# A change to a kernel

A Trainium2 kernel in raw Bass. Each change is traced through the code before it is run; then its result is given, and at the end why.

## The inputs

From the reference program:

~~~python
kernel_name = 'mk_adj_resnorm_d1_adj_r2_c26ffe'
_drawn_inputs = setup_inputs
def setup_inputs(seed: int=0):
    np.random.seed(seed)
    _w = jnp.asarray
    def _rec_inputs():
        import jax
        import jax.numpy as jnp
        _gk = jax.random.key(seed)
        x = 7.22e-05 + 1 * jax.random.normal(jax.random.fold_in(_gk, 1), (128, 64, 512), jnp.float32)
        _a = jax.random.bernoulli(jax.random.fold_in(_gk, 2), 0.125, (128, 64, 64))
        _a = jnp.logical_or(_a, jnp.eye(64, dtype=bool))
        adj = _a.astype(jnp.int32)
        return (x, adj)
    x, adj = _rec_inputs()
    def _L0_gnn_setup():
        import jax, jax.numpy as jnp
        import numpy as np
        import math
        D_MODEL = 512
        N_HEADS = 16
        D_HEAD = D_MODEL // N_HEADS
        B, S = (4, 1024)
        key = jax.random.key(seed)
        ks = jax.random.split(key, 10)
        x = jax.random.normal(ks[0], (B, S, D_MODEL), dtype=jnp.float32)
        mask = jax.random.randint(ks[1], (B, S, S), 0, 2, dtype=jnp.int32)
        eye = jnp.eye(S, dtype=jnp.int32)[None]
        mask = jnp.maximum(mask, eye)
        std = 1.0 / math.sqrt(D_MODEL)
        Wq = jax.random.normal(ks[2], (D_MODEL, D_MODEL), dtype=jnp.float32) * std
        Wk = jax.random.normal(ks[3], (D_MODEL, D_MODEL), dtype=jnp.float32) * std
        Wv = jax.random.normal(ks[4], (D_MODEL, D_MODEL), dtype=jnp.float32) * std
        Wo = jax.random.normal(ks[5], (D_MODEL, D_MODEL), dtype=jnp.float32) * std
        bq = jnp.zeros((D_MODEL,), dtype=jnp.float32)
        bk = jnp.zeros((D_MODEL,), dtype=jnp.float32)
        bv = jnp.zeros((D_MODEL,), dtype=jnp.float32)
        bo = jnp.zeros((D_MODEL,), dtype=jnp.float32)
        return {'x': x, 'mask': mask, 'Wq': Wq, 'bq': bq, 'Wk': Wk, 'bk': bk, 'Wv': Wv, 'bv': bv, 'Wo': Wo, 'bo': bo}
    _L0_gnn_all = _L0_gnn_setup()
    _L0_gnn_in = {k: v for k, v in _L0_gnn_all.items() if k in ('Wq', 'bq', 'Wk', 'bk', 'Wv', 'bv', 'Wo', 'bo')}
    del _L0_gnn_all
    return {'x': x, 'adj': adj, 'L0_gnn_Wq': _L0_gnn_in['Wq'], 'L0_gnn_bq': _L0_gnn_in['bq'], 'L0_gnn_Wk': _L0_gnn_in['Wk'], 'L0_gnn_bk': _L0_gnn_in['bk'], 'L0_gnn_Wv': _L0_gnn_in['Wv'], 'L0_gnn_bv': _L0_gnn_in['bv'], 'L0_gnn_Wo': _L0_gnn_in['Wo'], 'L0_gnn_bo': _L0_gnn_in['bo']}
def setup_inputs(seed=0):
    import zlib
    import numpy as np
    out = dict(_drawn_inputs(seed))
    spreads = {'L0_gnn_bq': (0.0, 0.1),
     'L0_gnn_bk': (0.0, 0.1),
     'L0_gnn_bv': (0.0, 0.1),
     'L0_gnn_bo': (0.0, 0.1)}
    factors = {}
    for name, (base, spread) in spreads.items():
        noise = np.random.default_rng([zlib.crc32(name.encode()), seed]).standard_normal(out[name].shape)
        drawn = base * np.exp(spread * noise) if base else spread * noise
        out[name] = jnp.asarray(drawn.astype(out[name].dtype))
    for name, factor in factors.items():
        out[name] = (out[name] * factor).astype(out[name].dtype)
    return out
~~~

## The kernel

This version passes the check below.

~~~python
from contextlib import ExitStack
import concourse.bass as bass
from concourse import mybir
F32 = mybir.dt.float32
F32R = mybir.dt.float32r
I32 = mybir.dt.int32
ALU = mybir.AluOpType
ACT = mybir.ActivationFunctionType
AX_X = mybir.AxisListType.X
P = 128
GRAPHS, NODES, D = 128, 64, 512
HEADS = 16
DH = D // HEADS
KC = D // P
HC = P // DH
SQ = 32
TILES = GRAPHS * NODES // P
GT = 4
GROUPS = TILES // GT
SCALE = float(DH) ** -0.5
EPS = 1e-5
MASKED = -3.0e38
DMA = 16
LOOP = 2 * GT
PEELED = 3
START = [("k", 0), ("q", 2), ("k", 1), ("q", 3), ("k", 2), ("k", 3)]
LAST = TILES - GT
UNITS = {LAST - 4: (0, 1), LAST - 3: (2,), LAST - 2: (3,), LAST - 1: (4, 5), LAST: (6,), LAST + 1: (7,)}
V_SHARED = LAST - GT + 1
WARM_START, WARM_PT, WARM_LAST_PT, WARM_LAST_OT = 9, 20, 12, 3
def wait_for(eng, sem, count):
    if not isinstance(count, int) or count > 0:
        eng.wait_ge(sem, count)
def attention_kernel(nc, xt_dram, x_dram, adj_dram, w_dram, b_dram, out_dram):
    ctx = ExitStack()
    with ctx:
        def sb(name, shape, dt=F32):
            return ctx.enter_context(nc.sbuf_tensor(name, shape, dt))
        def sem(name):
            return ctx.enter_context(nc.semaphore(name))
        w_hi = [sb(f"w{n}_hi", [P, KC, D], F32R) for n in "qkvo"]
        w_lo = [sb(f"w{n}_lo", [P, KC, D], F32R) for n in "qkvo"]
        x_raw = sb("x_raw", [P, 2, KC, D])
        x_hi = sb("x_hi", [P, 2, KC, D], F32R)
        x_lo = sb("x_lo", [P, 2, KC, D], F32R)
        qt = sb("qt", [P, 2, KC, D])
        kt = sb("kt", [P, 2, KC, D])
        kt_diag = sb("kt_diag", [P, KC, 2, HC, NODES])
        v = sb("v", [P, 2, D])
        row = sb("row", [P, 4, D])
        soft = sb("soft", [P, 2, HEADS * NODES])
        pt = sb("pt", [P, HEADS, P])
        ot_hi = sb("ot_hi", [P, KC, P], F32R)
        ot_lo = sb("ot_lo", [P, KC, P], F32R)
        adj = sb("adj", [P, GT, NODES], I32)
        bias = sb("bias", [P, 2, GT, NODES])
        bq = sb("bq", [P, KC])
        bk = sb("bk", [P, KC])
        bv = sb("bv", [P, D])
        bo = sb("bo", [P, D])
        top = sb("top", [P, 2, HEADS])
        total = sb("total", [P, 2, HEADS])
        inverse = sb("inverse", [P, 2, HEADS])
        stats = sb("stats", [P, 2, 6])
        moments = sb("moments", [P, 2, 2])
        shifted = sb("shifted", [P, 2, 1])
        rstd = sb("rstd", [P, 2, 1])
        eps = sb("eps", [P, 1])
        minus_half = sb("minus_half", [P, 1])
        psum_s = ctx.enter_context(nc.psum_tensor("psum_s", [P, 2, 2, D], F32))
        psum_ot = ctx.enter_context(nc.psum_tensor("psum_ot", [P, D], F32))
        psum_y = ctx.enter_context(nc.psum_tensor("psum_y", [P, D], F32))
        psum_v = ctx.enter_context(nc.psum_tensor("psum_v", [P, D], F32))
        psum_k = ctx.enter_context(nc.psum_tensor("psum_k", [P, D], F32))
        def y_bank(c):
            return {TILES - 2: psum_k, TILES - 1: psum_v}.get(c, psum_y)[:, :]
        wq_in = [sem(f"wq_in{n}") for n in range(KC)]
        wk_in = [sem(f"wk_in{n}") for n in range(KC)]
        x0_in = [sem(f"x0_in{n}") for n in range(KC)]
        w_in = {2: sem("wv_in"), 3: sem("wo_in")}
        b_in = sem("b_in")
        x_in = [sem("x_in0"), sem("x_in1")]
        adj_in = sem("adj_in")
        row_in = [sem(f"row_in{n}") for n in range(4)]
        stored = [sem(f"stored{n}") for n in range(4)]
        w_hi_done = sem("w_hi_done")
        w_lo_done = sem("w_lo_done")
        const_done, warm_done = sem("const_done"), sem("warm_done")
        x_hi_done = sem("x_hi_done")
        x_lo_done = sem("x_lo_done")
        q_proj, k_proj = sem("q_proj"), sem("k_proj")
        q_done, k_done = sem("q_done"), sem("k_done")
        bias_done = sem("bias_done")
        v_proj, v_done = sem("v_proj"), sem("v_done")
        v_copied = sem("v_copied")
        first_spread = sem("first_spread")
        spread_done = sem("spread_done")
        zeroed = sem("zeroed")
        scored = sem("scored")
        masked = sem("masked")
        topped = sem("topped")
        centred = sem("centred")
        exped = sem("exped")
        summed = sem("summed")
        inverted = sem("inverted")
        normed = sem("normed")
        squares_done = sem("squares_done")
        pt_done = sem("pt_done")
        mixed = sem("mixed")
        ot_hi_done = sem("ot_hi_done")
        ot_lo_done = sem("ot_lo_done")
        y_proj = sem("y_proj")
        row_biased = sem("row_biased")
        row_added = sem("row_added")
        row_stats = sem("row_stats")
        row_moments = sem("row_moments")
        row_shifted = sem("row_shifted")
        row_rstd = sem("row_rstd")
        row_done = sem("row_done")
        pe_went_on, dve_went_on, pool_went_on = sem("pe_went_on"), sem("dve_went_on"), sem("pool_went_on")
        w_raw = [qt[:, 1], kt[:, 1], row[:, :, :], soft[:, :, :].rearrange("p a (c n) -> p (a c) n", n=D)]
        def by_head(ap):
            return ap.rearrange("p (h k) -> p h k", k=NODES)
        def run_slots(eng, slot):
            for c in range(GT):
                slot(0, c)
            with eng.Fori(0, (GROUPS - 1 - PEELED) // 2) as i:
                for c in range(GT, GT + LOOP):
                    slot(i, c)
            for c in range(TILES - PEELED * GT, TILES + 3):
                slot(0, c)
        def norm(eng, ops, i, c):
            eng.wait_ge(inverted, 8 * i + c + 1)
            ops.tensor_tensor(by_head(soft[:, c % 2, :]), by_head(soft[:, c % 2, :]),
                              inverse[:, c % 2, :].unsqueeze(2).to_broadcast([P, HEADS, NODES]),
                              ALU.mult).then_inc(normed, 1)
        def spread(copy, c, r, chunks):
            f, t = slice(r * DH, (r + 1) * DH), c % GT
            return copy(kt_diag[f, chunks, :, r, :],
                        kt[f, c // GT % 2, chunks, t * P:(t + 1) * P].rearrange("p c (g k) -> p c g k", g=2))
        block = ctx.enter_context(nc.Block())
        @block.sync
        def _(sp):
            def load_x(i, c):
                g, buf = 2 * i + c // GT, c // GT % 2
                sp.dma_start(x_raw[:, buf], xt_dram[g]).then_inc(x_in[buf], DMA)
            def load_adj(i, c):
                sp.dma_start(adj[:, :, :], adj_dram[2 * i + c // GT]).then_inc(adj_in, DMA)
            def load_row(i, c):
                if c >= 4:
                    sp.wait_ge(stored[c % 4], DMA * (2 * i + c // 4))
                sp.dma_start(row[:, c % 4], x_dram[8 * i + c]).then_inc(row_in[c % 4], DMA)
            for kc in range(KC):
                sp.dma_start(w_raw[0][:, kc, :], w_dram[0][:, kc, :]).then_inc(wq_in[kc], DMA)
                sp.dma_start(x_raw[:, 0, kc, :], xt_dram[0, :, kc, :]).then_inc(x0_in[kc], DMA)
            for kc in range(KC):
                sp.dma_start(w_raw[1][:, kc, :], w_dram[1][:, kc, :]).then_inc(wk_in[kc], DMA)
            for dst, src in zip((bq, bk, bv, bo), b_dram):
                sp.dma_start(dst[:, :], src).then_inc(b_in, DMA)
            sp.dma_start(w_raw[2], w_dram[2]).then_inc(w_in[2], DMA)
            load_adj(0, 0)
            load_x(0, GT)
            sp.dma_start(w_raw[3], w_dram[3]).then_inc(w_in[3], DMA)
            sp.wait_ge(x_hi_done, KC)
            sp.wait_ge(x_lo_done, KC)
            load_x(0, 2 * GT)
            sp.wait_ge(w_hi_done, 3 * KC)
            sp.wait_ge(w_lo_done, 3 * KC)
            def slot(i, c):
                T = 8 * i + c
                if c % GT == 0 and c < TILES - GT:
                    sp.wait_ge(bias_done, 2 * i + c // GT + 1)
                    load_adj(i, c + GT)
                if c % GT == 0 and c < TILES - 3 * GT:
                    sp.wait_ge(x_hi_done, T + 2 * GT)
                    sp.wait_ge(x_lo_done, T + 2 * GT)
                    load_x(i, c + 3 * GT)
                if c < TILES:
                    load_row(i, c)
                if c >= 3:
                    sp.wait_ge(row_done, T - 2)
                    sp.dma_start(out_dram[T - 3], row[:, (c - 3) % 4]).then_inc(stored[(c - 3) % 4], DMA)
            run_slots(sp, slot)
            for n in range(4):
                sp.wait_ge(stored[n], DMA * TILES // 4)
        @block.tensor
        def _(pe):
            def split_matmul(out, kc, left_hi, left_lo, right_hi, right_lo):
                nc.tensor.matmul(out, left_hi, right_hi, start=kc == 0, stop=False)
                nc.tensor.matmul(out, left_hi, right_lo, start=False, stop=False)
                return nc.tensor.matmul(out, left_lo, right_hi, start=False, stop=kc == KC - 1)
            def project_v(i, c, kc):
                T, buf, at = 8 * i + c, c // GT % 2, slice(c % GT * P, (c % GT + 1) * P)
                if kc == 0:
                    if c == 0:
                        pe.wait_ge(w_hi_done, 3 * KC)
                        pe.wait_ge(w_lo_done, 3 * KC)
                    if c <= LAST - GT:
                        pe.wait_ge(q_done, T + GT)
                    elif len(UNITS.get(c - 1, ())) > 1:
                        pe.wait_ge(q_done, LAST + UNITS[c - 1][1] // 2 + 1)
                    else:
                        pe.wait_ge(v_done, T)
                last = split_matmul(psum_v[:, :], kc, x_hi[:, buf, kc, at], x_lo[:, buf, kc, at],
                                    w_hi[2][:, kc, :], w_lo[2][:, kc, :])
                if kc == KC - 1:
                    last.then_inc(v_proj, 1)
            def project_q_chunk(i, c, kc, bank):
                buf, m = c // GT % 2, slice(c % GT * P, (c % GT + 1) * P)
                return split_matmul(bank, kc, w_hi[0][:, kc, m], w_lo[0][:, kc, m],
                                    x_hi[:, buf, kc, :], x_lo[:, buf, kc, :])
            def project_q(i, c):
                if c < GT:
                    pe.wait_ge(q_done, c)
                else:
                    pe.wait_ge(v_done, 8 * i + c - GT + 1)
                for kc in range(KC):
                    last = project_q_chunk(i, c, kc, psum_v[:, :])
                last.then_inc(q_proj, 1)
            def project_k(i, c, bank=psum_k[:, :]):
                J, buf, m = 8 * i + c, c // GT % 2, slice(c % GT * P, (c % GT + 1) * P)
                if c != 3:
                    wait_for(pe, k_done, J)
                if c % GT == 0 and c > 0:
                    pe.wait_ge(x_hi_done, J + GT)
                    pe.wait_ge(x_lo_done, J + GT)
                for kc in range(KC):
                    if c == 0:
                        pe.wait_ge(w_hi_done, KC + kc + 1)
                        pe.wait_ge(w_lo_done, KC + kc + 1)
                    last = split_matmul(bank, kc, w_hi[1][:, kc, m], w_lo[1][:, kc, m],
                                        x_hi[:, buf, kc, :], x_lo[:, buf, kc, :])
                last.then_inc(k_proj, 1)
            def project_unit(n, bank):
                buf, half, w, proj = LAST // GT % 2, n // 4 * 2 * P, 1 - n % 2, (k_proj, q_proj)[n % 2]
                if n == 0:
                    pe.wait_ge(x_hi_done, TILES)
                    pe.wait_ge(x_lo_done, TILES)
                for m in (n // 2 % 2 * 2, n // 2 % 2 * 2 + 1):
                    for kc in range(KC):
                        last = split_matmul(bank[:, m % 2 * 2 * P:(m % 2 + 1) * 2 * P], kc,
                                            w_hi[w][:, kc, m * P:(m + 1) * P], w_lo[w][:, kc, m * P:(m + 1) * P],
                                            x_hi[:, buf, kc, half:half + 2 * P], x_lo[:, buf, kc, half:half + 2 * P])
                last.then_inc(proj, 1)
            def score(i, c, kc):
                T, buf, t = 8 * i + c, c // GT % 2, c % GT
                if t == 0 and c < LAST:
                    pe.wait_ge(q_done, T + kc + 1)
                elif t % 2 == 0 and c >= LAST:
                    pe.wait_ge(q_done, LAST + t + kc // 2 + 1)
                if c == 0:
                    pe.wait_ge(first_spread, kc + 1)
                elif kc == 0:
                    pe.wait_ge(spread_done, T)
                if kc == 0:
                    wait_for(pe, masked, T - 1)
                for graph in range(2):
                    rows = slice(t * P + graph * NODES, t * P + (graph + 1) * NODES)
                    last = nc.tensor.matmul(
                        psum_s[graph * NODES:(graph + 1) * NODES, c % 2, kc // 2,
                               kc % 2 * HC * NODES:(kc % 2 + 1) * HC * NODES],
                        qt[:, buf, kc, rows], kt_diag[:, kc, graph, :, :].rearrange("p h k -> p (h k)"),
                        start=True, stop=True)
                if kc == KC - 1:
                    last.then_inc(scored, 1)
            def mix(i, c):
                T = 8 * i + c
                pe.wait_ge(pt_done, T + 1)
                pe.wait_ge(v_done, T + 1)
                pe.sem_inc(pe_went_on, 1)
                for h in range(HEADS):
                    r, kc = h % HC, h // HC
                    last = nc.tensor.matmul(psum_ot[r * DH:(r + 1) * DH, kc * P:(kc + 1) * P],
                                            v[:, c % 2, h * DH:(h + 1) * DH], pt[:, h, :],
                                            start=True, stop=True)
                last.then_inc(mixed, 1)
            def project_out(i, c):
                T = 8 * i + c
                pe.wait_ge(ot_hi_done, T + 1)
                if c == TILES - 2:
                    pe.wait_ge(q_done, TILES)
                elif c == TILES - 1:
                    pe.wait_ge(v_copied, TILES - V_SHARED)
                else:
                    wait_for(pe, row_added, T)
                if c == 0:
                    pe.wait_ge(w_hi_done, 4 * KC)
                    pe.wait_ge(w_lo_done, 4 * KC)
                for kc in range(KC):
                    nc.tensor.matmul(y_bank(c), ot_hi[:, kc, :], w_hi[3][:, kc, :], start=kc == 0, stop=False)
                    nc.tensor.matmul(y_bank(c), ot_hi[:, kc, :], w_lo[3][:, kc, :], start=False, stop=False)
                pe.wait_ge(ot_lo_done, T + 1)
                for kc in range(KC):
                    last = nc.tensor.matmul(y_bank(c), ot_lo[:, kc, :], w_hi[3][:, kc, :],
                                            start=False, stop=kc == KC - 1)
                last.then_inc(y_proj, 1)
            def slot(i, c):
                if c < TILES:
                    for kc in range(KC):
                        score(i, c, kc)
                    if c == TILES - 1:
                        mix(0, c - 2)
                    for kc in range(KC):
                        project_v(i, c, kc)
                if 2 <= c <= TILES + 1:
                    project_out(i, c - 2)
                if c < LAST - GT:
                    project_k(i, c + GT)
                    project_q(i, c + GT)
                elif c in UNITS:
                    n = UNITS[c][0]
                    pe.wait_ge((q_done, k_done)[n % 2], LAST + (n + 1) // 2)
                    project_unit(n, psum_k)
                    if len(UNITS[c]) > 1:
                        pe.wait_ge(v_done, c + 1)
                        project_unit(UNITS[c][1], psum_v)
                if c in (TILES - 1, TILES):
                    pe.wait_ge(v_copied, TILES - V_SHARED)
                    keep_warm(WARM_PT if c < TILES else WARM_LAST_PT)
                if 1 <= c <= TILES and c != TILES - 2:
                    mix(i, c - 1)
                if c == TILES:
                    keep_warm(WARM_LAST_OT)
            def keep_warm(count):
                for _ in range(count):
                    nc.tensor.matmul(psum_v[:, :], w_hi[3][:, 0, 0:P], w_hi[3][:, 0, :], start=True, stop=True)
            pe.wait_ge(warm_done, 1)
            keep_warm(WARM_START)
            for kc in range(KC):
                pe.wait_ge(w_hi_done, kc + 1)
                pe.wait_ge(w_lo_done, kc + 1)
                pe.wait_ge(x_hi_done, kc + 1)
                pe.wait_ge(x_lo_done, kc + 1)
                first = project_q_chunk(0, 0, kc, psum_v[:, :])
                second = project_q_chunk(0, 1, kc, psum_ot[:, :])
            first.then_inc(q_proj, 1)
            second.then_inc(q_proj, 1)
            for project, c in START:
                if project == "q":
                    project_q(0, c)
                elif c < 3:
                    project_k(0, c)
                else:
                    project_k(0, c, psum_ot[:, :])
            run_slots(pe, slot)
        @block.scalar
        def _(act):
            def split_x(i, c):
                buf, t = c // GT % 2, c % GT
                if t == 0:
                    act.wait_ge(x_in[buf], DMA * (i + c // GT // 2 + (1 if buf else 0)))
                    if c >= 2 * GT:
                        act.wait_ge(q_proj, 8 * i + c - GT)
                if c >= 2 * GT:
                    act.wait_ge(v_proj, 8 * i + c - 2 * GT + 1)
                rows = slice(t * P, (t + 1) * P)
                nc.scalar.copy(x_hi[:, buf, :, rows], x_raw[:, buf, :, rows]).then_inc(x_hi_done, 1)
            def read_q(i, c, bank=psum_v[:, :]):
                J, buf, m = 8 * i + c, c // GT % 2, c % GT
                act.wait_ge(q_proj, J + 1)
                if c >= 2 * GT:
                    act.wait_ge(scored, J - m - GT)
                nc.scalar.activation(qt[:, buf, m, :], bank, ACT.Identity,
                                     bias=bq[:, m:m + 1], scale=1.0).then_inc(q_done, 1)
            def read_k(i, c, bank=psum_k[:, :]):
                J, buf, m = 8 * i + c, c // GT % 2, c % GT
                act.wait_ge(k_proj, J + 1)
                if c >= 2 * GT:
                    act.wait_ge(scored, J - m - GT)
                nc.scalar.activation(kt[:, buf, m, :], bank, ACT.Identity,
                                     bias=bk[:, m:m + 1], scale=1.0).then_inc(k_done, 1)
            def read_unit(n, bank):
                buf, half = LAST // GT % 2, n // 4 * 2 * P
                to, b, proj, done = ((kt, bk, k_proj, k_done), (qt, bq, q_proj, q_done))[n % 2]
                act.wait_ge(proj, LAST + n // 2 + 1)
                act.wait_ge(scored, LAST - GT)
                for m in (n // 2 % 2 * 2, n // 2 % 2 * 2 + 1):
                    last = nc.scalar.activation(
                        to[:, buf, m, half:half + 2 * P], bank[:, m % 2 * 2 * P:(m % 2 + 1) * 2 * P],
                        ACT.Identity, bias=b[:, m:m + 1], scale=1.0)
                last.then_inc(done, 1)
            def copy_v(c):
                act.wait_ge(v_proj, c + 1)
                act.wait_ge(mixed, c - 1)
                nc.scalar.copy(v[:, c % 2, :], psum_v[:, :]).then_inc(v_copied, 1)
            def exp(i, c):
                T = 8 * i + c
                act.wait_ge(centred, T + 1)
                nc.scalar.activation(soft[:, c % 2, :], soft[:, c % 2, :], ACT.Exp,
                                     scale=SCALE).then_inc(exped, 1)
            def spread_k(i, c):
                T = 8 * i + c
                act.wait_ge(scored, T)
                if c >= LAST:
                    if c % 2 == 0:
                        act.wait_ge(k_done, LAST + c % GT + 2)
                elif c % GT == 0:
                    act.wait_ge(k_done, T + GT)
                for r in range(HC):
                    last = spread(nc.scalar.copy, c, r, slice(0, KC))
                last.then_inc(spread_done, 1)
            def read_ot(i, c):
                T = 8 * i + c
                act.wait_ge(mixed, T + 1)
                wait_for(act, y_proj, T)
                nc.scalar.copy(ot_hi[:, :, :].rearrange("p c q -> p (c q)"), psum_ot[:, :]).then_inc(ot_hi_done, 1)
            def slot(i, c):
                early = (c + 1) % GT != 0 or c >= LAST - GT
                if c < TILES - 1 and early:
                    spread_k(i, c + 1)
                if c < TILES - 2 * GT:
                    split_x(i, c + 2 * GT)
                if V_SHARED <= c < TILES:
                    copy_v(c)
                if c < TILES:
                    exp(i, c)
                if c < LAST - GT:
                    read_k(i, c + GT)
                elif c in UNITS:
                    read_unit(UNITS[c][0], psum_k)
                if c < TILES - 1 and not early:
                    spread_k(i, c + 1)
                if c < LAST - GT:
                    read_q(i, c + GT)
                elif len(UNITS.get(c, ())) > 1:
                    read_unit(UNITS[c][1], psum_v)
                if 1 <= c <= TILES:
                    read_ot(i, c - 1)
            def split_w(n, kc):
                if n == 0:
                    act.wait_ge(wq_in[kc], DMA)
                elif n == 1:
                    act.wait_ge(wk_in[kc], DMA)
                elif kc == 0:
                    act.wait_ge(w_in[n], DMA)
                nc.scalar.copy(w_hi[n][:, kc, :], w_raw[n][:, kc, :]).then_inc(w_hi_done, 1)
            for kc in range(KC):
                split_w(0, kc)
                act.wait_ge(x0_in[kc], DMA)
                nc.scalar.copy(x_hi[:, 0, kc, :], x_raw[:, 0, kc, :]).then_inc(x_hi_done, 1)
            for kc in range(KC):
                split_w(1, kc)
            act.wait_ge(b_in, DMA * 4)
            read_q(0, 0)
            read_q(0, 1, psum_ot[:, :])
            for n, (project, c) in enumerate(START):
                if project == "q":
                    read_q(0, c)
                elif c < 3:
                    read_k(0, c)
                else:
                    read_k(0, c, psum_ot[:, :])
                for part in (n % 2 * 2, n % 2 * 2 + 1):
                    if n < 2:
                        split_w(2, part)
                    elif n < 4:
                        split_x(0, GT + part)
                    else:
                        split_w(3, part)
            run_slots(act, slot)
        @block.vector
        def _(dve):
            def split_x(i, c):
                buf, rows = c // GT % 2, slice(c % GT * P, (c % GT + 1) * P)
                dve.wait_ge(x_hi_done, 8 * i + c + 1)
                nc.vector.tensor_tensor(x_lo[:, buf, :, rows], x_raw[:, buf, :, rows],
                                        x_hi[:, buf, :, rows].bitcast(F32), ALU.subtract).then_inc(x_lo_done, 1)
            def read_v(i, c):
                T = 8 * i + c
                dve.wait_ge(v_proj, T + 1)
                wait_for(dve, mixed, T - 1)
                nc.vector.tensor_tensor(v[:, c % 2, :], psum_v[:, :], bv[:, :], ALU.add).then_inc(v_done, 1)
            def mask(i, c):
                T = 8 * i + c
                if c % GT == 0:
                    dve.wait_ge(bias_done, 2 * i + c // GT + 1)
                dve.wait_ge(scored, T + 1)
                wait_for(dve, pt_done, T - 1)
                nc.vector.tensor_tensor(
                    by_head(soft[:, c % 2, :]),
                    psum_s[:, c % 2].rearrange("p b (h k) -> p (b h) k", k=NODES),
                    bias[:, c // GT % 2, c % GT, :].unsqueeze(1).to_broadcast([P, HEADS, NODES]),
                    ALU.add).then_inc(masked, 1)
                dve.wait_ge(masked, T + 1)
                nc.vector.tensor_reduce(top[:, c % 2, :], by_head(soft[:, c % 2, :]), AX_X,
                                        ALU.max).then_inc(topped, 1)
            def transpose(i, c):
                T = 8 * i + c
                dve.wait_ge(normed, T + 1)
                wait_for(dve, mixed, T)
                for graph in range(2):
                    own = slice(graph * NODES, (graph + 1) * NODES)
                    last = nc.vector.transpose(pt[own, :, own], by_head(soft[own, c % 2, :]))
                last.then_inc(squares_done, 1)
                dve.wait_ge(squares_done, T + 1)
                for q0 in range(0, P, SQ):
                    half = q0 // SQ % 2
                    k0 = q0 + SQ * (1 - 2 * half)
                    keys = slice((1 - half) * SQ, (2 - half) * SQ)
                    last = nc.vector.transpose(pt[k0:k0 + SQ, :, q0:q0 + SQ],
                                               by_head(soft[q0:q0 + SQ, c % 2, :])[:, :, keys])
                last.then_inc(pt_done, 1)
            def sum_up(i, c):
                T = 8 * i + c
                dve.wait_ge(exped, T + 1)
                nc.vector.tensor_reduce(total[:, c % 2, :], by_head(soft[:, c % 2, :]), AX_X,
                                        ALU.add).then_inc(summed, 1)
                dve.wait_ge(summed, T + 1)
                nc.vector.reciprocal(inverse[:, c % 2, :], total[:, c % 2, :]).then_inc(inverted, 1)
            def split_ot(i, c):
                T = 8 * i + c
                dve.wait_ge(ot_hi_done, T + 1)
                wait_for(dve, y_proj, T)
                nc.vector.tensor_tensor(ot_lo[:, :, :].rearrange("p c q -> p (c q)"), psum_ot[:, :],
                                        ot_hi[:, :, :].rearrange("p c q -> p (c q)").bitcast(F32),
                                        ALU.subtract).then_inc(ot_lo_done, 1)
            def add_row(i, c):
                T = 8 * i + c
                dve.wait_ge(y_proj, T + 1)
                dve.wait_ge(row_biased, T + 1)
                nc.vector.tensor_tensor(row[:, c % 4, :], y_bank(c), row[:, c % 4, :],
                                        ALU.add).then_inc(row_added, 1)
                dve.wait_ge(row_added, T + 1)
                nc.vector.bn_stats(stats[:, c % 2, :], row[:, c % 4, :]).then_inc(row_stats, 1)
                dve.wait_ge(row_stats, T + 1)
                dve.sem_inc(dve_went_on, 1)
                nc.vector.bn_aggr(moments[:, c % 2, :], stats[:, c % 2, :]).then_inc(row_moments, 1)
            def norm_row(i, c):
                T = 8 * i + c
                dve.wait_ge(row_rstd, T + 1)
                nc.vector.tensor_scalar(row[:, c % 4, :], row[:, c % 4, :], moments[:, c % 2, 0:1],
                                        rstd[:, c % 2, :], ALU.subtract, ALU.mult).then_inc(row_done, 1)
            def slot(i, c):
                if c < TILES:
                    mask(i, c)
                if c < V_SHARED:
                    read_v(i, c)
                if 1 <= c < TILES:
                    transpose(i, c - 1)
                if c < TILES:
                    sum_up(i, c)
                if c < TILES - 1:
                    if c >= 3:
                        norm_row(i, c - 3)
                    if c >= 2:
                        add_row(i, c - 2)
                    if c >= 1:
                        split_ot(i, c - 1)
                elif c == TILES - 1:
                    norm(dve, nc.vector, 0, c)
                    split_ot(0, c - 1)
                    transpose(0, c)
                    norm_row(0, c - 3)
                    add_row(0, c - 2)
                elif c == TILES:
                    split_ot(0, c - 1)
                    add_row(0, c - 2)
                    norm_row(0, c - 3)
                elif c == TILES + 1:
                    add_row(0, c - 2)
                    norm_row(0, c - 3)
                else:
                    norm_row(0, c - 3)
            def split_w(n, kc):
                dve.wait_ge(w_hi_done, n * KC + kc + 1)
                nc.vector.tensor_tensor(w_lo[n][:, kc, :], w_raw[n][:, kc, :],
                                        w_hi[n][:, kc, :].bitcast(F32), ALU.subtract).then_inc(w_lo_done, 1)
            nc.vector.memset(w_hi[3][:, 0, :].bitcast(F32), 0.0).then_inc(warm_done, 1)
            for kc in range(KC):
                split_w(0, kc)
                dve.wait_ge(x_hi_done, kc + 1)
                nc.vector.tensor_tensor(x_lo[:, 0, kc, :], x_raw[:, 0, kc, :],
                                        x_hi[:, 0, kc, :].bitcast(F32), ALU.subtract).then_inc(x_lo_done, 1)
            def spread_first(kc):
                dve.wait_ge(k_done, kc + 1)
                for r in range(HC):
                    last = spread(nc.vector.tensor_copy, 0, r, slice(kc, kc + 1))
                last.then_inc(first_spread, 1)
            for kc in range(KC):
                split_w(1, kc)
            dve.wait_ge(zeroed, 1)
            spread_first(0)
            for kc in range(KC):
                split_w(2, kc)
            spread_first(1)
            dve.wait_ge(b_in, DMA * 4)
            for c in range(GT, 2 * GT):
                split_x(0, c)
            for half in range(2):
                spread_first(2 + half)
                split_w(3, 2 * half)
                split_w(3, 2 * half + 1)
            dve.wait_ge(w_lo_done, 4 * KC)
            run_slots(dve, slot)
        @block.gpsimd
        def _(pool):
            def split_x(i, c):
                buf, rows = c // GT % 2, slice(c % GT * P, (c % GT + 1) * P)
                if c == 2 * GT:
                    pool.wait_ge(x_lo_done, c)
                pool.wait_ge(x_hi_done, 8 * i + c + 1)
                nc.gpsimd.tensor_tensor(x_lo[:, buf, :, rows], x_raw[:, buf, :, rows],
                                        x_hi[:, buf, :, rows].bitcast(F32), ALU.subtract).then_inc(x_lo_done, 1)
            def add_bv(c):
                pool.wait_ge(v_copied, c - V_SHARED + 1)
                nc.gpsimd.tensor_tensor(v[:, c % 2, :], v[:, c % 2, :], bv[:, :], ALU.add).then_inc(v_done, 1)
            def make_bias(i, c):
                g, buf = 2 * i + c // GT, c // GT % 2
                pool.wait_ge(adj_in, DMA * (g + 1))
                if c >= 2 * GT:
                    pool.wait_ge(masked, 4 * g - GT)
                pool.sem_inc(pool_went_on, 1)
                nc.gpsimd.tensor_scalar(bias[:, buf], adj[:, :, :], 0.0, MASKED, ALU.is_equal,
                                        ALU.mult).then_inc(bias_done, 1)
            def add_bo(i, c):
                T = 8 * i + c
                pool.wait_ge(row_in[c % 4], DMA * (2 * i + c // 4 + 1))
                nc.gpsimd.tensor_tensor(row[:, c % 4, :], row[:, c % 4, :], bo[:, :],
                                        ALU.add).then_inc(row_biased, 1)
            def centre(i, c):
                pool.wait_ge(topped, 8 * i + c + 1)
                nc.gpsimd.tensor_tensor(by_head(soft[:, c % 2, :]), by_head(soft[:, c % 2, :]),
                                        top[:, c % 2, :].unsqueeze(2).to_broadcast([P, HEADS, NODES]),
                                        ALU.subtract).then_inc(centred, 1)
            def make_rstd(i, c):
                T = 8 * i + c
                pool.wait_ge(row_moments, T + 1)
                nc.gpsimd.tensor_tensor(shifted[:, c % 2, :], moments[:, c % 2, 1:2], eps[:, :],
                                        ALU.add).then_inc(row_shifted, 1)
                pool.wait_ge(row_shifted, T + 1)
                nc.gpsimd.tensor_tensor(rstd[:, c % 2, :], shifted[:, c % 2, :], minus_half[:, :],
                                        ALU.pow).then_inc(row_rstd, 1)
            def slot(i, c):
                if c < TILES:
                    centre(i, c)
                if V_SHARED <= c < TILES:
                    add_bv(c)
                if c < TILES - 2 * GT:
                    split_x(i, c + 2 * GT)
                if c % GT == 1 and c < TILES - GT:
                    make_bias(i, c + GT)
                if c < TILES - 1:
                    norm(pool, nc.gpsimd, i, c)
                if 2 <= c <= TILES + 1:
                    make_rstd(i, c - 2)
                if c < TILES:
                    add_bo(i, c)
            nc.gpsimd.memset(pt[:, :, :], 0.0)
            nc.gpsimd.memset(kt_diag[:, :, :, :, :], 0.0).then_inc(zeroed, 1)
            nc.gpsimd.memset(eps[:, :], EPS)
            nc.gpsimd.memset(minus_half[:, :], -0.5).then_inc(const_done, 1)
            pool.wait_ge(const_done, 1)
            make_bias(0, 0)
            pool.wait_ge(b_in, DMA * 4)
            run_slots(pool, slot)
def kernel(x, adj, L0_gnn_Wq, L0_gnn_bq, L0_gnn_Wk, L0_gnn_bk, L0_gnn_Wv, L0_gnn_bv, L0_gnn_Wo, L0_gnn_bo):
    import numpy as np
    import concourse.bacc as bacc
    from concourse.bass_utils import run_bass_kernel_spmd
    x, adj = np.asarray(x), np.asarray(adj)
    rows = x.reshape(TILES, P, D)
    arrays = {
        "xt": np.ascontiguousarray(x.reshape(GROUPS, GT * P, KC, P).transpose(0, 3, 2, 1)),
        "x": np.ascontiguousarray(rows),
        "adj": np.ascontiguousarray(adj.reshape(GROUPS, GT, P, NODES).transpose(0, 2, 1, 3)),
    }
    for name, w in zip("qkvo", (L0_gnn_Wq, L0_gnn_Wk, L0_gnn_Wv, L0_gnn_Wo)):
        arrays["w" + name] = np.ascontiguousarray(np.asarray(w).reshape(KC, P, D).transpose(1, 0, 2))
    for name, b in zip("qkvo", (L0_gnn_bq, L0_gnn_bk, L0_gnn_bv, L0_gnn_bo)):
        b = np.asarray(b)
        arrays["b" + name] = np.ascontiguousarray(b.reshape(KC, P).T if name in "qk" else b.reshape(1, D))
    arrays = {f"in_{n}": a for n, a in arrays.items()}
    nc = bacc.Bacc("TRN2", target_bir_lowering=False, num_devices=1)
    dram = {n: nc.dram_tensor(n, a.shape, mybir.dt.from_np(a.dtype), kind="ExternalInput").ap()
            for n, a in arrays.items()}
    out = nc.dram_tensor("out_rows", (TILES, P, D), F32, kind="ExternalOutput").ap()
    by_feature = [dram[f"in_b{n}"] for n in "qk"]
    on_all_rows = [dram[f"in_b{n}"].to_broadcast([P, D]) for n in "vo"]
    attention_kernel(nc, dram["in_xt"], dram["in_x"], dram["in_adj"], [dram[f"in_w{n}"] for n in "qkvo"],
                     by_feature + on_all_rows, out)
    result = run_bass_kernel_spmd(nc, [arrays], core_ids=[0])
    return result.results[0]["out_rows"].reshape(GRAPHS, NODES, D)
~~~

## The check

Each version is built for the chip and then run in the instruction-level simulator with its race detector on. The run must end, and the outputs must be finite and agree with the reference within bounds. A version can fail by a data race, a semaphore race, a deadlock, NaN or inf, wrong values, a read of memory that it has not written, or a refusal by the build. The simulator fills memory that was never written with NaN and refuses most reads of bytes that still belong to an earlier tile.

## Change 1, to the kernel above

~~~diff
--- before.py
+++ after.py
@@ -44,8 +44,9 @@
         x_hi = sb("x_hi", [P, 2, KC, D], F32R)
         x_lo = sb("x_lo", [P, 2, KC, D], F32R)
         qt = sb("qt", [P, 2, KC, D])
-        kt = sb("kt", [P, 2, KC, D])
-        kt_diag = sb("kt_diag", [P, KC, 2, HC, NODES])
+        kt = sb("kt", [P, 2, KC, 2 * GT, 2, NODES])
+        in_slot = sb("in_slot", [P, 2])
+        bk_slot = sb("bk_slot", [P, 2, KC])
         v = sb("v", [P, 2, D])
         row = sb("row", [P, 4, D])
         soft = sb("soft", [P, 2, HEADS * NODES])
@@ -93,9 +94,8 @@
         bias_done = sem("bias_done")
         v_proj, v_done = sem("v_proj"), sem("v_done")
         v_copied = sem("v_copied")
-        first_spread = sem("first_spread")
-        spread_done = sem("spread_done")
-        zeroed = sem("zeroed")
+        slots_done = sem("slots_done")
+        bk_done = sem("bk_done")
         scored = sem("scored")
         masked = sem("masked")
         topped = sem("topped")
@@ -118,7 +118,8 @@
         row_rstd = sem("row_rstd")
         row_done = sem("row_done")
         pe_went_on, dve_went_on, pool_went_on = sem("pe_went_on"), sem("dve_went_on"), sem("pool_went_on")
-        w_raw = [qt[:, 1], kt[:, 1], row[:, :, :], soft[:, :, :].rearrange("p a (c n) -> p (a c) n", n=D)]
+        w_raw = [qt[:, 1], kt[:, 1].rearrange("p c g s k -> p (c g s k)")[:, 0:KC * D].rearrange("p (c n) -> p c n", n=D),
+                 row[:, :, :], soft[:, :, :].rearrange("p a (c n) -> p (a c) n", n=D)]
         def by_head(ap):
             return ap.rearrange("p (h k) -> p h k", k=NODES)
         def run_slots(eng, slot):
@@ -134,10 +135,8 @@
             ops.tensor_tensor(by_head(soft[:, c % 2, :]), by_head(soft[:, c % 2, :]),
                               inverse[:, c % 2, :].unsqueeze(2).to_broadcast([P, HEADS, NODES]),
                               ALU.mult).then_inc(normed, 1)
-        def spread(copy, c, r, chunks):
-            f, t = slice(r * DH, (r + 1) * DH), c % GT
-            return copy(kt_diag[f, chunks, :, r, :],
-                        kt[f, c // GT % 2, chunks, t * P:(t + 1) * P].rearrange("p c (g k) -> p c g k", g=2))
+        def by_graph(ap):
+            return ap.rearrange("p (g k) -> p g k", k=NODES)
         block = ctx.enter_context(nc.Block())
         @block.sync
         def _(sp):
@@ -246,21 +245,22 @@
                 T, buf, t = 8 * i + c, c // GT % 2, c % GT
                 if t == 0 and c < LAST:
                     pe.wait_ge(q_done, T + kc + 1)
+                    pe.wait_ge(k_done, T + kc + 1)
                 elif t % 2 == 0 and c >= LAST:
                     pe.wait_ge(q_done, LAST + t + kc // 2 + 1)
-                if c == 0:
-                    pe.wait_ge(first_spread, kc + 1)
-                elif kc == 0:
-                    pe.wait_ge(spread_done, T)
+                    pe.wait_ge(k_done, LAST + t + kc // 2 + 1)
                 if kc == 0:
                     wait_for(pe, masked, T - 1)
+                if kc == 0 or t == 0:
+                    pe.sem_inc(pe_went_on, 1)
                 for graph in range(2):
                     rows = slice(t * P + graph * NODES, t * P + (graph + 1) * NODES)
-                    last = nc.tensor.matmul(
-                        psum_s[graph * NODES:(graph + 1) * NODES, c % 2, kc // 2,
-                               kc % 2 * HC * NODES:(kc % 2 + 1) * HC * NODES],
-                        qt[:, buf, kc, rows], kt_diag[:, kc, graph, :, :].rearrange("p h k -> p (h k)"),
-                        start=True, stop=True)
+                    for pair in range(2):
+                        f = slice(pair * 2 * DH, (pair + 1) * 2 * DH)
+                        last = nc.tensor.matmul(
+                            psum_s[graph * NODES:(graph + 1) * NODES, c % 2, pair, kc * 2 * NODES:(kc + 1) * 2 * NODES],
+                            qt[f, buf, kc, rows], kt[f, buf, kc, 2 * t + graph, :, :].rearrange("p s k -> p (s k)"),
+                            start=True, stop=True)
                 if kc == KC - 1:
                     last.then_inc(scored, 1)
             def mix(i, c):
@@ -271,7 +271,7 @@
                 for h in range(HEADS):
                     r, kc = h % HC, h // HC
                     last = nc.tensor.matmul(psum_ot[r * DH:(r + 1) * DH, kc * P:(kc + 1) * P],
-                                            v[:, c % 2, h * DH:(h + 1) * DH], pt[:, h, :],
+                                            v[:, c % 2, h * DH:(h + 1) * DH], pt[:, r // 2 * 2 * KC + kc * 2 + r % 2, :],
                                             start=True, stop=True)
                 last.then_inc(mixed, 1)
             def project_out(i, c):
@@ -367,17 +367,25 @@
                 act.wait_ge(k_proj, J + 1)
                 if c >= 2 * GT:
                     act.wait_ge(scored, J - m - GT)
-                nc.scalar.activation(kt[:, buf, m, :], bank, ACT.Identity,
-                                     bias=bk[:, m:m + 1], scale=1.0).then_inc(k_done, 1)
+                for s in range(2):
+                    last = nc.scalar.activation(kt[:, buf, m, :, s, :], by_graph(bank), ACT.Identity,
+                                                bias=bk_slot[:, s, m:m + 1], scale=in_slot[:, s:s + 1])
+                last.then_inc(k_done, 1)
             def read_unit(n, bank):
                 buf, half = LAST // GT % 2, n // 4 * 2 * P
-                to, b, proj, done = ((kt, bk, k_proj, k_done), (qt, bq, q_proj, q_done))[n % 2]
+                proj, done = ((k_proj, k_done), (q_proj, q_done))[n % 2]
                 act.wait_ge(proj, LAST + n // 2 + 1)
                 act.wait_ge(scored, LAST - GT)
                 for m in (n // 2 % 2 * 2, n // 2 % 2 * 2 + 1):
-                    last = nc.scalar.activation(
-                        to[:, buf, m, half:half + 2 * P], bank[:, m % 2 * 2 * P:(m % 2 + 1) * 2 * P],
-                        ACT.Identity, bias=b[:, m:m + 1], scale=1.0)
+                    part = bank[:, m % 2 * 2 * P:(m % 2 + 1) * 2 * P]
+                    if n % 2:
+                        last = nc.scalar.activation(qt[:, buf, m, half:half + 2 * P], part,
+                                                    ACT.Identity, bias=bq[:, m:m + 1], scale=1.0)
+                    else:
+                        for s in range(2):
+                            last = nc.scalar.activation(
+                                kt[:, buf, m, half // NODES:half // NODES + 4, s, :], by_graph(part), ACT.Identity,
+                                bias=bk_slot[:, s, m:m + 1], scale=in_slot[:, s:s + 1])
                 last.then_inc(done, 1)
             def copy_v(c):
                 act.wait_ge(v_proj, c + 1)
@@ -388,26 +396,12 @@
                 act.wait_ge(centred, T + 1)
                 nc.scalar.activation(soft[:, c % 2, :], soft[:, c % 2, :], ACT.Exp,
                                      scale=SCALE).then_inc(exped, 1)
-            def spread_k(i, c):
-                T = 8 * i + c
-                act.wait_ge(scored, T)
-                if c >= LAST:
-                    if c % 2 == 0:
-                        act.wait_ge(k_done, LAST + c % GT + 2)
-                elif c % GT == 0:
-                    act.wait_ge(k_done, T + GT)
-                for r in range(HC):
-                    last = spread(nc.scalar.copy, c, r, slice(0, KC))
-                last.then_inc(spread_done, 1)
             def read_ot(i, c):
                 T = 8 * i + c
                 act.wait_ge(mixed, T + 1)
                 wait_for(act, y_proj, T)
                 nc.scalar.copy(ot_hi[:, :, :].rearrange("p c q -> p (c q)"), psum_ot[:, :]).then_inc(ot_hi_done, 1)
             def slot(i, c):
-                early = (c + 1) % GT != 0 or c >= LAST - GT
-                if c < TILES - 1 and early:
-                    spread_k(i, c + 1)
                 if c < TILES - 2 * GT:
                     split_x(i, c + 2 * GT)
                 if V_SHARED <= c < TILES:
@@ -418,8 +412,6 @@
                     read_k(i, c + GT)
                 elif c in UNITS:
                     read_unit(UNITS[c][0], psum_k)
-                if c < TILES - 1 and not early:
-                    spread_k(i, c + 1)
                 if c < LAST - GT:
                     read_q(i, c + GT)
                 elif len(UNITS.get(c, ())) > 1:
@@ -441,6 +433,7 @@
             for kc in range(KC):
                 split_w(1, kc)
             act.wait_ge(b_in, DMA * 4)
+            act.wait_ge(bk_done, 2)
             read_q(0, 0)
             read_q(0, 1, psum_ot[:, :])
             for n, (project, c) in enumerate(START):
@@ -571,25 +564,15 @@
                 dve.wait_ge(x_hi_done, kc + 1)
                 nc.vector.tensor_tensor(x_lo[:, 0, kc, :], x_raw[:, 0, kc, :],
                                         x_hi[:, 0, kc, :].bitcast(F32), ALU.subtract).then_inc(x_lo_done, 1)
-            def spread_first(kc):
-                dve.wait_ge(k_done, kc + 1)
-                for r in range(HC):
-                    last = spread(nc.vector.tensor_copy, 0, r, slice(kc, kc + 1))
-                last.then_inc(first_spread, 1)
             for kc in range(KC):
                 split_w(1, kc)
-            dve.wait_ge(zeroed, 1)
-            spread_first(0)
             for kc in range(KC):
                 split_w(2, kc)
-            spread_first(1)
             dve.wait_ge(b_in, DMA * 4)
             for c in range(GT, 2 * GT):
                 split_x(0, c)
-            for half in range(2):
-                spread_first(2 + half)
-                split_w(3, 2 * half)
-                split_w(3, 2 * half + 1)
+            for kc in range(KC):
+                split_w(3, kc)
             dve.wait_ge(w_lo_done, 4 * KC)
             run_slots(dve, slot)
         @block.gpsimd
@@ -645,13 +628,20 @@
                     make_rstd(i, c - 2)
                 if c < TILES:
                     add_bo(i, c)
+            for r in range(HC):
+                for s in range(2):
+                    nc.gpsimd.memset(in_slot[r * DH:(r + 1) * DH, s:s + 1],
+                                     1.0 if r % 2 == s else 0.0).then_inc(slots_done, 1)
+                    pool.wait_ge(slots_done, r * 2 + s + 1)
             nc.gpsimd.memset(pt[:, :, :], 0.0)
-            nc.gpsimd.memset(kt_diag[:, :, :, :, :], 0.0).then_inc(zeroed, 1)
             nc.gpsimd.memset(eps[:, :], EPS)
             nc.gpsimd.memset(minus_half[:, :], -0.5).then_inc(const_done, 1)
             pool.wait_ge(const_done, 1)
             make_bias(0, 0)
             pool.wait_ge(b_in, DMA * 4)
+            for s in range(2):
+                nc.gpsimd.tensor_scalar(bk_slot[:, s, :], bk[:, :], in_slot[:, s:s + 1], None,
+                                        ALU.mult).then_inc(bk_done, 1)
             run_slots(pool, slot)
 def kernel(x, adj, L0_gnn_Wq, L0_gnn_bq, L0_gnn_Wk, L0_gnn_bk, L0_gnn_Wv, L0_gnn_bv, L0_gnn_Wo, L0_gnn_bo):
     import numpy as np
~~~

### Trace

1. The diff, in order.
   - `kt` becomes `[P, 2, KC, 8, 2, 64]`. `kt_diag` goes, and `in_slot` and `bk_slot` arrive.
   - Semaphores `first_spread`, `spread_done` and `zeroed` go; `slots_done` and `bk_done` come.
   - `w_raw[1]` becomes a view of the first 2048 floats of `kt[:, 1]`.
   - `spread` goes and `by_graph` comes.
   - `score` gets `k_done` waits, a `sem_inc`, and K=64 matmuls by `pair` into banks `(c % 2, pair)`.
   - `mix` gets a new index into `pt`.
   - `read_k` and `read_unit` write two scaled copies.
   - `spread_k` and its waits go; ACT gains `wait_ge(bk_done, 2)`.
   - `spread_first` and the `zeroed` wait go from the vector engine.
   - Pool fills `in_slot` and `bk_slot`, and no longer clears `kt_diag`.

2. Space. Per partition:
   - weights 65536, the three x buffers 49152, `qt` 16384, `kt` 32768: 163840 together.
   - `v` 4096, `row` 8192, `soft` 8192, `pt` 8192, `ot_*` 4096: 196608.
   - `adj` 1024, `bias` 2048, `bv` and `bo` 4096: 203776, plus small tensors of about 550 bytes.
   - The total is about 204330 against about 212,800 usable, so it fits.

3. The `w_raw[1]` view. `kt[:, 1]` holds 4*8*2*64 = 4096 floats, the view takes 2048, and it reshapes to `[P, 4, 512]` as the DMA expects. The first K write into buffer 1 is `read_k(0, 4)`, behind `k_proj` >= 5. PE reaches that projection only after `project_v(0, 0, 0)`, which waits `w_lo_done` >= 12, so both readers of the raw weights are done.

4. Are the scale and bias constants written before use? The eight memsets of `in_slot` cover partitions 0, 32, 64 and 96 for both columns, with value 1.0 where `r % 2 == s`. Each is followed by a wait on `slots_done`, from 1 up to 8. `bk_slot` reads `bk` after `b_in` >= 64 and `in_slot` after `slots_done` 8. ACT waits `bk_done` >= 2 before any `read_k`, which also orders `in_slot`. A [P,1] scale and bias are pointer operands that the Trainium skill, "ScalarE: Activation LUTs", allows.

5. Can that new ACT wait hang? Pool first runs `make_bias(0, 0)`, needing `adj_in` >= 16, then waits `b_in`. On sync, `load_adj(0, 0)` and the bias loads come before its first wait. Pool needs nothing from ACT there, so no cycle forms.

6. What does removing `zeroed` expose? The vector engine used it before writing `kt_diag`, and it also followed the `pt` memset. Its first write to `pt` is `transpose(0, 0)`, behind `normed` >= 1. Pool produces that after its memsets, the `const_done` wait and `centre`/`norm`. PE reads `pt` only after `pt_done`. The off-diagonal zeros therefore remain and stay ordered.

7. Layout of K. `by_graph(bank)` is `[P, 8, 64]`, matching `kt[:, buf, m, :, s, :]`. For partition group r, slot `s = r % 2` holds K plus bias, and the other slot holds 0*K + 0 = 0. Tile t, graph g reads index `2 * t + g`, which is column 128t + 64g of the bank: correct. Every slot is written, including those of `read_unit`, where `half` 0 gives indices 0:4 and 256 gives 4:8.

8. Head order. For pair p, rows 64p to 64p+63 hold r = 2p and 2p+1. Output columns `kc*128 + s*64 + k` form head `4kc + 2p + s`. After `mask` flattens `(b h)`, its position is 8p + 2kc + s. `mix` reads `r // 2 * 8 + kc * 2 + r % 2`. For h = 6, r = 2, kc = 1: position 10, against score position 8*1 + 2*1 + 0 = 10. For h = 15, r = 3, kc = 3: 8+6+1 = 15. The middle stages treat positions alike, with one mask per graph row shared by all heads.

9. Do the K=64 matmuls collide in PSUM? The PSUM page of the Trainium skill warns that two row tiles of one tiling mode writing one bank × quadrant at the same time can raise an error. Pair 0 uses rows 0-63 and bank `(c % 2, 0)`; pair 1 uses rows 64-127 and bank `(c % 2, 1)`. No bank sees two row tiles within or across kc. Graphs differ in column tile, partitions 0-63 and 64-127. Starts 0 and 64 suit the array. A result is 128 columns, inside one bank. Each matmul is its own group with `start=True`, so cleared bits lose no sum. The reader `mask` waits `scored`, and overwriting waits `masked` T-1. Matmuls complete in program order per the TensorE page, so the single increment covers both pairs.

10. Are K values ready? At c = 0, kc needs `k_done` 1 to 4, supplied by the START reads. At a middle T = 8, it needs 9 to 12, supplied in slots 4 to 7. At c = 60, kc 0-1 needs 61 (unit 0) and kc 2-3 needs 62 (unit 2). At c = 62, it needs 63 (unit 4, slot 59) and 64 (unit 6, slot 60). All projections precede the score on PE. Odd t inherits the waits from the tile before.

11. Is K overwritten while PE reads it? In slot T, `read_k` writes J = T+4 and waits `scored` >= J - m - 4. J = 8 waits 4, so tiles 0-3 of buffer 0 have finished; J = 14 (m = 2) waits 8, so tiles 4-7 of buffer 1 have. Units wait `scored` >= 56, covering tiles 52-55; later halves land on disjoint indices. The wait now guards a PE reader directly.

12. Did other ACT accesses lean on `spread_k`'s `scored` wait? `exp` waits `centred`, `split_x` waits `q_proj` and `v_proj`, `read_ot` waits `mixed`; none needs it. `psum_ot`, last read by `read_k(0, 3)`, is rewritten by `mix(0, 0)`, and PE saw `k_done` >= 4 in the first score. Each `k_done` increment sits on the last activation of its read, in a strict FIFO engine, so the bank is free when it fires.

13. The extra `sem_inc(pe_went_on, 1)` is absent for c = 62, kc > 0, where two waits precede the matmul. `project_v(0, 0, 0)` issues three waits in a row with none, so it is not a requirement on correctness. Nothing waits on `pe_went_on`; its count ends near 176.

14. Weighing. No fault was followed through. The riskiest new access is the row-tiled score matmul, closed by `psum_s[..., c % 2, pair, ...]` giving each row tile its own bank; next is the direct PE read of `kt`, closed by `act.wait_ge(scored, J - m - GT)`. Small doubt stays over builder acceptance of 64-row fp32 tiles and the Pool pointer scalar. The forecast is a pass.

Verdict before the run: it passes the check (chance of passing: 89 in 100).

### Result

The version passed the check. It also gave the right result on a Trainium2 chip.

## Why change 1 passed

A near version failed with a data race:

~~~text
RaceCondition: Serialization hazard (Pool instruction with Q7 core 0 writing SBUF partitions 32-47 then Pool instruction with Q7 core 2 writing SBUF partitions 32-47): the earlier instruction is Pool instruction #8 and engine Pool is only synchronized with Pool instructions through #4 when the current instruction issues; two Q7 cores both reading, or both writing, the same 16 SBUF partitions at the same time can corrupt data and hang the Pool engine (seen on trn2 hardware). Make the Pool engine wait for the earlier instruction's completion before it issues the current one.
Earlier instruction:
[cut]
~~~

From that version to this one:

~~~diff
--- before.py
+++ after.py
@@ -252,4 +252,6 @@
                 if kc == 0:
                     wait_for(pe, masked, T - 1)
+                if kc == 0 or t == 0:
+                    pe.sem_inc(pe_went_on, 1)
                 for graph in range(2):
                     rows = slice(t * P + graph * NODES, t * P + (graph + 1) * NODES)
@@ -629,6 +631,7 @@
             for r in range(HC):
                 for s in range(2):
-                    last = nc.gpsimd.memset(in_slot[r * DH:(r + 1) * DH, s:s + 1], 1.0 if r % 2 == s else 0.0)
-            last.then_inc(slots_done, 1)
+                    nc.gpsimd.memset(in_slot[r * DH:(r + 1) * DH, s:s + 1],
+                                     1.0 if r % 2 == s else 0.0).then_inc(slots_done, 1)
+                    pool.wait_ge(slots_done, r * 2 + s + 1)
             nc.gpsimd.memset(pt[:, :, :], 0.0)
             nc.gpsimd.memset(eps[:, :], EPS)
@@ -637,5 +640,4 @@
             make_bias(0, 0)
             pool.wait_ge(b_in, DMA * 4)
-            pool.wait_ge(slots_done, 1)
             for s in range(2):
                 nc.gpsimd.tensor_scalar(bk_slot[:, s, :], bk[:, :], in_slot[:, s:s + 1], None,
~~~

The easiest place to break is the run of Pool memsets. A Pool compute instruction counts its Q7 cores from the operand's start partition. The memset of `in_slot[32:64]` (r = 1) therefore gives partitions 32-47 to core 0, while a memset starting at 0 over all 128 partitions, such as `nc.gpsimd.memset(pt[:, :, :], 0.0)`, gives them to core 2. Queue order does not hold core 2 back until core 0 has finished.

The passing version puts `.then_inc(slots_done, 1)` on each memset and `pool.wait_ge(slots_done, r * 2 + s + 1)` after it. The last wait, for 8, stands before the `pt` memset, so all eight have completed by then.

The near version incremented only after the last memset and waited `slots_done` >= 1 after `make_bias(0, 0)`, too late for `pt`. Its message names core 0 and then core 2 writing 32-47. The pair is likely an r = 1 `in_slot` memset and the `pt` memset, since the text is cut. The two writes touch different tensors, so the fault is shared partitions between cores, not shared bytes.

The deciding rule is in the message. The GPSIMD page supports its basis: consecutive Pool instructions are no barrier between cores. Elsewhere, per-pair banks in `score` keep row tiles apart, and `scored` guards the rewriting of `kt`.

The trace in hindsight. The pass was forecast rightly, but the riskiest place was not tested. Step 4 recorded the eight memsets and the waits from 1 up to 8, and used them only to show that `in_slot` is written before it is read. It never asked which Q7 cores serve partitions 32-47 in the `in_slot` and `pt` memsets. Steps 9 and 11 closed the PSUM and `kt` risks soundly. The result settles step 14's doubts over 64-row fp32 matmuls and the Pool pointer scalar, and the chip run gave the right result.

To carry over. When a change adds Pool compute instructions that start at a partition other than 0, work out the Q7 core of each 16-partition block from each operand's start, and look for a completion wait before a neighbouring Pool instruction puts another core on that block, even when the tensors differ.
